# A change to a kernel

A Trainium2 kernel in raw Bass. Each change is traced through the code before it is run; then its result is given, and at the end why.

## The inputs

From the reference program:

~~~python
kernel_name = 'mk_xattn_ffn_d1_seqx_r4_da0f9e'
~~~

The reference program's inputs, by name, type and shape:

~~~text
x: float32 [2, 1024, 256]
ctx_1024: float32 [2, 77, 256]
mask_BxSxS2_ik0: int32 [2, 1024, 77]
L0_xattn_Wq: float32 [256, 256]
L0_xattn_bq: float32 [256]
L0_xattn_Wk: float32 [256, 256]
L0_xattn_bk: float32 [256]
L0_xattn_Wv: float32 [256, 256]
L0_xattn_bv: float32 [256]
L0_xattn_Wo: float32 [256, 256]
L0_xattn_bo: float32 [256]
L0_ffn_ln1_g: float32 [256]
L0_ffn_ln1_b: float32 [256]
L0_ffn_attn_w: float32 [256, 256]
L0_ffn_ln2_g: float32 [256]
L0_ffn_ln2_b: float32 [256]
L0_ffn_gate_w: float32 [8, 256]
L0_ffn_gate_proj: float32 [8, 1024, 256]
L0_ffn_up_proj: float32 [8, 1024, 256]
L0_ffn_down_proj: float32 [8, 256, 1024]
~~~

## The kernel

This version passes the check below. Parts that the changes do not touch are left out, as marked.

~~~python
from contextlib import ExitStack
import concourse.bass as bass
from concourse import mybir
F32 = mybir.dt.float32
F32R = mybir.dt.float32r
BF16 = mybir.dt.bfloat16
I32 = mybir.dt.int32
U32 = mybir.dt.uint32
ALU = mybir.AluOpType
ACT = mybir.ActivationFunctionType
AX_X = mybir.AxisListType.X
P = 128
BATCH, SEQ, D, KEYS = 2, 1024, 256, 77
HEADS, HD = 16, 16
KD = D // P
# ... lines 16 to 29 stand in the diff
BLOCKS = FULL_BLOCKS + EXPERTS - 1
USUAL_BLOCKS = FULL_BLOCKS + EXPERTS // 2
SPARE = EXPERTS - 1
# ... lines 33 to 41 left out
EPS = 1e-5
NEG = -1e9
SCALE = 1.0 / HD ** 0.5
def chunk_heads(c):
# ... lines 46 to 51 stand in the diff
    first = np.array([chunk_heads(c)[0] for c in range(CHUNKS)])
    return (head[:, :, None] == first[None, :, None] + np.arange(CHUNK_SLOTS)).astype(np.float32)
PT_ROUNDS = -(-CHUNKS // 4)
SMALL, CONSTS = 4, 8
CHUNK_SLOTS = max(chunk_heads(c)[1] for c in range(CHUNKS))
# ... lines 57 to 67 left out
def number(step):
    return step.unroll * step[0] + step[1]
LN1, XT, QK, PV, PROJ, LN2, MIX, LIST, SCATTER = range(9)
def within(tile, count):
    t = number(tile)
    return not isinstance(t, int) or 0 <= t < count
def wait_count(eng, sem, count):
    if not isinstance(count, int) or count > 0:
        eng.wait_ge(sem, count)
def wait_apart(eng, sem, count, met):
    eng.wait_ge(sem, count)
    eng.sem_inc(met, 1)
def pipeline(eng, body, count, lag, first, unroll=2, begin=0):
# ... lines 81 to 88 left out
def xattn_moe(nc, x, ctx, mask, wqT, wkT, wvT, woT, awT, gwT, columns, bv, bo, slot_rows, experts, out):
    with ExitStack() as stack:
        def sb(name, shape, dt=F32):
            return stack.enter_context(nc.sbuf_tensor(name, shape, dt))
        def sem(name):
            return stack.enter_context(nc.semaphore(name))
        z2_rows = nc.dram_tensor("z2_rows", (TOKENS + P, D), F32).ap()
        acc_rows = nc.dram_tensor("acc_rows", (TOKENS + P, D), F32).ap()
        v_rows = nc.dram_tensor("v_rows", (SCORES, BATCH * VW), F32).ap()
# ... lines 98 to 116 stand in the diff
        shift = [sb(f"shift{i}", [P, 2]) for i in range(4)]
        rows = sb("rows", [P, GATHERS, D])
        xn = rows[:, 0:2, :]
        xnT = sb("xnT", [P, 2, KD, P])
        s_max = sb("s_max", [P, 2, HEADS])
        o_rec = sb("o_rec", [P, 2, HEADS])
        o_sb = sb("o_sb", [P, 2, D])
        z2 = rows[:, 2:4, :]
        tT = sb("tT", [P, 2, KD, P])
        expert_f = sb("expert_f", [P, EXPERTS])
        list_base = sb("list_base", [P, EXPERTS])
        top = sb("top", [P, 2, 8])
        top_i = sb("top_i", [P, 2, 8], U32)
        top_f = sb("top_f", [P, 2, TOPK])
        hot = sb("hot", [P, 2, TOPK, EXPERTS])
        chosen = sb("chosen", [P, 2, EXPERTS], BF16)
        before = sb("before", [P, 2, EXPERTS], BF16)
        place = sb("place", [P, 2, EXPERTS])
# ... lines 135 to 138 left out
        gap = sb("gap", [P, 2, 1])
        e2 = sb("e2", [P, 2, 1])
# ... lines 141 to 144 left out
        J = BLOCKS + 1
# ... lines 146 to 158 left out
        first = sb("first", [1, J])
# ... lines 160 to 177 left out
        y = o_sb
        tiles_only = ExitStack()
        def tile_sb(name, shape):
# ... lines 181 to 187 stand in the diff
        p_sb = tile_sb("p_sb", [P, 2, SCORES])
        pT = tile_sb("pT", [P, 2, CHUNKS, P])
        v_heads = tile_sb("v_heads", [P, HEADS, BATCH, VW])
        v_flat = tile_sb("v_flat", [P, CHUNKS, BATCH, VW])
        slots = tile_sb("slots", [P, CHUNKS, CHUNK_SLOTS])
# ... lines 193 to 195 left out
        wq_sb, wk_sb, wv_sb, wo_sb, aw_sb = (tile_sb(n, [P, KD, D]) for n in ("wq", "wk", "wv", "wo", "aw"))
        xf, z, h = (tile_sb(n, [P, 2, D]) for n in ("xf", "z", "h"))
        qT, oT, uT = (tile_sb(n, [P, 2, KD, P]) for n in ("qT", "oT", "uT"))
# ... lines 199 to 211 left out
        consts = sem("consts")
        sel_step, head_step = sem("sel_step"), sem("head_step")
        ctxT_ps, ctxT_done, k_ps, v_ps, k_done, v_done, v_out, v_in, v_split = (
            sem(n) for n in ("ctxT_ps", "ctxT_done", "k_ps", "v_ps", "k_done", "v_done", "v_out", "v_in", "v_split"))
        ceil_step, ceil_done, xb_done = sem("ceil_step"), sem("ceil_done"), sem("xb_done")
        st = [sem(f"st{i}") for i in range(4)]
        var = [sem(f"var{i}") for i in range(4)]
        eps = [sem(f"eps{i}") for i in range(4)]
        rs = [sem(f"rs{i}") for i in range(4)]
        sh = [sem(f"sh{i}") for i in range(4)]
        xn_done, xnT_ps, xnT_done, q_ps, q_done = (
            sem(n) for n in ("xn_done", "xnT_ps", "xnT_done", "q_ps", "q_done"))
        s_ps, s_done, max_done, sub_done, p_done, pT_ps, pT_done = (
            sem(n) for n in ("s_ps", "s_done", "max_done", "sub_done", "p_done", "pT_ps", "pT_done"))
        o_ps, orec_done, o_done, oT_ps, oT_done, wo_ps, x1_done = (
            sem(n) for n in ("o_ps", "orec_done", "o_done", "oT_ps", "oT_done", "wo_ps", "x1_done"))
        xf_done, z_done, uT_ps, uT_done, aw_ps, h_done, z2_done, tT_ps, tT_done, lg_ps = (
            sem(n) for n in ("xf_done", "z_done", "uT_ps", "uT_done", "aw_ps", "h_done", "z2_done",
                             "tT_ps", "tT_done", "lg_ps"))
        acc_done, acc_out = sem("acc_done"), sem("acc_out")
        z2_out = [sem(f"z2_out{i}") for i in range(2)]
        pad_out, fill_done, fill_out = sem("pad_out"), sem("fill_done"), sem("fill_out")
        top_done, topi_done, topf_done, hot_done, chosen_done, before_done, gap_done, e2_done, rank_ps = (
            sem(n) for n in ("top_done", "topi_done", "topf_done", "hot_done", "chosen_done",
                             "before_done", "gap_done", "e2_done", "rank_ps"))
        place_done, picked_done, esum_done, w1_done, pair_done = (
            sem(n) for n in ("place_done", "picked_done", "esum_done", "w1_done", "pair_done"))
# ... lines 239 to 247 left out
        dve_met, pool_met = sem("dve_met"), sem("pool_met")
# ... lines 249 to 255 left out
        def of(tensor, tile):
            return tensor[:, number(tile)]
# ... lines 258 to 331 left out
        def _(pool):
# ... lines 333 to 335 left out
            nc.gpsimd.memset(ones[:, :], 1.0).then_inc(consts, 1)
            nc.gpsimd.memset(half_neg[:, :], -0.5).then_inc(consts, 1)
            nc.gpsimd.memset(v_heads[:, :, :, HD:VW], 1.0).then_inc(consts, 1)
            nc.gpsimd.memset(before[:, 0, :], 0.0).then_inc(consts, 1)
            pool.wait_ge(sel_step, 3)
            nc.gpsimd.affine_select(out=ident[:, :], in_=ident[:, :], compare_op=ALU.not_equal, fill=1.0,
                                    base=0, pattern=[[-1, P]], channel_multiplier=1).then_inc(consts, 1)
            nc.gpsimd.affine_select(out=below[:, :], in_=below[:, :], compare_op=ALU.is_ge, fill=1.0,
# ... lines 344 to 350 stand in the diff
            nc.gpsimd.iota(tokens[:, :, :], pattern=[[P, TILES], [0, TOPK]], base=0, channel_multiplier=1).then_inc(iota_done, 1)
            nc.gpsimd.memset(fill[:, :, 1], 0).then_inc(iota_done, 1)
            nc.gpsimd.memset(zeros[:, :], 0.0).then_inc(iota_done, 1)
            def add_bias(i):
                pool.wait_ge(x_in[i], 32)
# ... lines 356 to 383 stand in the diff
                    for k in range(TOPK):
# ... lines 385 to 397 stand in the diff
                                                ALU.subtract).then_inc(sub_done, 1)
            pipeline(pool, tiles, TILES, SCATTER, SCATTER)
            def split(slot, expert):
# ... lines 401 to 403 left out
            for par in range(2):
                pool.wait_ge(listed[par], 16 * TOPK * TILES // 2)
                pool.wait_ge(z2_out[par], 16 * TILES // 2)
# ... lines 407 to 447 left out
        def _(act_e):
# ... lines 449 to 451 left out
            act_e.dma_start(slots[:, :, :], slot_rows).then_inc(small_in, 16)
# ... lines 453 to 455 left out
            act_e.wait_ge(small_in, 16 * SMALL)
            def tiles(it):
                t0, t1, t2, t3, t4, t5, t6, t7 = (back(it, lag) for lag in (LN1, XT, QK, PV, PROJ, LN2, MIX, LIST))
                def weights_out(r):
# ... lines 460 to 505 stand in the diff
            def split(slot, expert):
                for k in range(KD):
                    at, cols = k * 2 * INTER, 2 * INTER
                    nc.scalar.activation(weights(split_w, slot, SPLIT, at, cols),
                                         weights(w_raw, slot, WCOLS, at, cols), ACT.Copy).then_inc(gu_hi[k], 1)
            act_e.wait_ge(acc_out, 16 * TILES)
            act_e.wait_ge(raw_ready, 1)
# ... lines 513 to 515 left out
            def experts_(it, only=None):
# ... lines 517 to 533 left out
                if has(a):
                    act_e.wait_ge(tb_ps, number(a) + 1)
                    wait_count(act_e, tbl_done, number(a) - 1)
                    for k in range(KD):
                        nc.scalar.activation(tbT[:, a.par, k, :], bank[6][:, k * P:(k + 1) * P], ACT.Identity,
                                             bias=vecs[:, b2_c, k:k + 1], scale=vecs[:, g2_c, k:k + 1]).then_inc(tb_done, 1)
# ... lines 540 to 542 left out
        def _(dve):
            dve.wait_ge(iota_done, 6)
            nc.vector.tensor_scalar(fill[:, :, 0], fill[:, :, 0], P - 1, TOKENS, ALU.bitwise_and, ALU.bitwise_or).then_inc(fill_done, 1)
# ... lines 546 to 555 stand in the diff
                nc.vector.tensor_scalar(shift[norm][:, par:par + 1], mv[norm][:, par, 0:1], rstd[norm][:, par:par + 1], -1.0,
                                        ALU.mult, ALU.mult).then_inc(sh[norm], 1)
            def norm_apply(norm, dst, src, t, done):
                dve.wait_ge(rs[norm], number(t) + 1)
                nc.vector.tensor_scalar(dst, src, mv[norm][:, t[1], 0:1], rstd[norm][:, t[1]:t[1] + 1],
# ... lines 561 to 566 stand in the diff
                        if number(t0) == SCATTER:
# ... lines 568 to 621 stand in the diff
                    nc.vector.tensor_tensor(hot[:, par, :, :], expert_f[:, :].unsqueeze(1).to_broadcast([P, TOPK, EXPERTS]),
# ... lines 623 to 670 stand in the diff
                    wait_count(dve, listed[par], 16 * TOPK * t7[0])
                    weight = pair[:, par, :, :].bitcast(F32)
                    dve.wait_ge(esum_done, n)
                    nc.vector.reciprocal(weight[:, 0, 1:2], e_sum[:, par, :]).then_inc(w1_done, 1)
                    dve.wait_ge(picked_done, n)
                    with nc.allow_low_precision(reason="one of eight is not 0: a whole number under 2^24"):
                        nc.vector.tensor_reduce(pos[:, par, :], picked[:, par, :, :], AX_X, ALU.add)
# ... lines 678 to 683 stand in the diff
            dve.wait_ge(consts, CONSTS)
            dve.wait_ge(v_ps, 1)
            for b in range(BATCH):
# ... lines 687 to 703 stand in the diff
            nc.vector.tensor_scalar(ceil_f[:, :, :], mask_i, 0.0, 3e38, ALU.not_equal, ALU.mult).then_inc(ceil_step, 1)
            dve.wait_ge(ceil_step, 1)
            nc.vector.tensor_scalar(ceil_f[:, :, :], ceil_f[:, :, :], NEG / SCALE, None, ALU.add).then_inc(ceil_step, 1)
            dve.wait_ge(ceil_step, 2)
# ... lines 708 to 710 left out
            nc.vector.tensor_scalar(over[0:1, 0, :], steps[0:1, 0:TILES], float(P), None, ALU.mult).then_inc(router_const, 1)
# ... lines 712 to 807 left out
        def _(pe):
# ... lines 809 to 828 left out
            def tiles(it):
                t1, t2, t3, t4, t5, t6, t7 = (back(it, lag) for lag in (XT, QK, PV, PROJ, LN2, MIX, LIST))
                def transposed(dst, src):
                    for k in range(KD):
                        done = nc.tensor.transpose(dst[:, k * P:(k + 1) * P], src[:, k * P:(k + 1) * P], ident[:, :])
                    return done
                def row_product(dst, rows_T, w):
                    for k in range(KD):
                        done = nc.tensor.matmul(dst, rows_T[:, k, :], w[:, k, :], start=k == 0, stop=k == KD - 1)
                    return done
# ... lines 839 to 936 stand in the diff
            nc.tensor.matmul(bank[0][:, 0:EXPERTS], ones[:, :], before[:, 0, :], start=True, stop=True).then_inc(cnt_ps, 1)
            pe.wait_ge(place_done, TILES)
            pe.wait_ge(tab_done, 1)
            def three_products(dst, hi, lo, parity, at, cols, first, last):
# ... lines 941 to 953 left out
            def experts_(it, only=None):
# ... lines 955 to 980 left out
                if has(c):
# ... lines 982 to 988 left out
                    last.then_inc(y_ps, 1)
            pipeline(pe, experts_, USUAL_BLOCKS, 2, 4, GATHERS)
            blocks_behind(pe, experts_, 2)
_INS = ["x", "ctx", "mask", "wqT", "wkT", "wvT", "woT", "awT", "gwT", "columns", "bv", "bo", "slot_rows", "experts"]
def kernel(**inputs):
    import numpy as np
    import concourse.bacc as bacc
# ... lines 996 to 1010 stand in the diff
    arrays, args = {}, []
    for name in _INS:
        v = np.ascontiguousarray(laid[name])
# ... lines 1014 to 1019 left out
~~~

## The check

Each version is built for the chip and then run in the instruction-level simulator with its race detector on. The run must end, and the outputs must be finite and agree with the reference within bounds. A version can fail by a data race, a semaphore race, a deadlock, NaN or inf, wrong values, a read of memory that it has not written, or a refusal by the build. The simulator fills memory that was never written with NaN and refuses most reads of bytes that still belong to an earlier tile. The race detector takes semaphore waits and drains, with what follows from them, as order. Queue order serves between TensorE's matmuls and transposes, except in the row-tile case below; on another engine it does not order a compute instruction's write after an earlier compute instruction's read, whatever the distance. It also counts as data races, when nothing orders them, two engines on one PSUM bank and 32-partition quadrant, reads included; two matmuls from different row tiles of one tiling mode into one bank and quadrant; and two Pool instructions in which different Q7 cores both read or both write the same 16 partitions, the cores being counted from each operand's start partition. A wait on an engine's compute instruction covers its earlier compute instructions. Most reads of SBUF or PSUM bytes last written under another tensor's name are refused, padding included.

## Change 1, to the kernel above

~~~diff
--- before.py
+++ after.py
@@ -16,14 +16,16 @@
 TOKENS = BATCH * SEQ
 TILES = TOKENS // P
 HALF_HEADS = HEADS // KD
-BANK_HEADS = 512 // KEYS
+ROW_GROUPS, PAIR = 4, 2
+STRIP = P // ROW_GROUPS
+BANK_HEADS = KD * PAIR
 SCORES = HEADS * KEYS
-FULL_BANKS = HEADS // BANK_HEADS
-FULL_HEADS = FULL_BANKS * BANK_HEADS
-RANKS_AT = (HEADS - FULL_HEADS) * KEYS
+BANK_SCORES = BANK_HEADS * KEYS
+PART_BANKS = ROW_GROUPS // 2
+PART_HEADS = PART_BANKS * BANK_HEADS
 CHUNKS = -(-SCORES // P)
-LOGITS_AT = HEADS * (HD + 1)
 VW = HD + 1
+LOGITS_AT = HEADS * VW
 EXPERTS, INTER, TOPK = 8, 1024, 2
 IC = INTER // P
 FULL_BLOCKS = TOKENS * TOPK // P
@@ -46,6 +48,11 @@
     width = min(P, SCORES - c * P)
     first = c * P // KEYS
     return first, (c * P + width - 1) // KEYS - first + 1
+def head_columns():
+    import numpy as np
+    r, m, q = np.meshgrid(np.arange(ROW_GROUPS), np.arange(KD), np.arange(PAIR), indexing="ij")
+    head = (m * HALF_HEADS + r * PAIR + q).reshape(-1)
+    return (head[:, None] * HD + np.arange(HD)[None, :]).reshape(-1)
 def slot_rows():
     import numpy as np
     head = (np.arange(CHUNKS)[None, :] * P + np.arange(P)[:, None]) // KEYS
@@ -98,19 +105,20 @@
         lists = nc.dram_tensor("lists", (LIST_ROWS, 2), I32).ap()
         psum = stack.enter_context(nc.psum_tensor("psum", [P, 8, 512], F32))
         bank = [psum[:, i, :] for i in range(8)]
+        o_bank, h_bank, qx_bank, proj_bank = bank[4], bank[5][:, 0:D], bank[6], bank[7][:, 0:D]
+        ranks_ps = bank[ROW_GROUPS - 1][:, BANK_SCORES:BANK_SCORES + EXPERTS]
         ident = sb("ident", [P, P])
         below = sb("below", [P, P], BF16)
         ones = sb("ones", [P, P], BF16)
         half_neg = sb("half_neg", [P, 1])
-        head_of = sb("head_of", [P, HALF_HEADS])
-        row_i = sb("row_i", [P, HALF_HEADS], I32)
-        row_f = sb("row_f", [P, HALF_HEADS])
+        head_of = sb("head_of", [P, PAIR])
+        row_i = sb("row_i", [P, PAIR], I32)
         gw_sb = sb("gw", [P, KD, EXPERTS])
         vecs = sb("vecs", [P, 6, KD])
         bq_c, bk_c, g1_c, b1_c, g2_c, b2_c = range(6)
         bv_sb = sb("bv", [P, D])
         bo_sb = sb("bo", [P, D])
-        stats = sb("stats", [P, 2, 6])
+        stats = sb("stats", [P, 4, 6])
         mv = [sb(f"mv{i}", [P, 2, 2]) for i in range(4)]
         var_eps = [sb(f"var_eps{i}", [P, 2]) for i in range(4)]
         rstd = [sb(f"rstd{i}", [P, 2]) for i in range(4)]
@@ -181,7 +189,7 @@
             return tiles_only.enter_context(nc.sbuf_tensor(name, shape, F32))
         x1_sb = tile_sb("x1_sb", [P, TILES, D])
         x_sb = tile_sb("x_sb", [P, TILES, D])
-        k_diag = tile_sb("k_diag", [P, BATCH, KD, HALF_HEADS, KEYS])
+        k_pair = tile_sb("k_pair", [P, BATCH, KD, PAIR, KEYS])
         ceil_f = tile_sb("ceil_f", [P, TILES, KEYS])
         mask_i = ceil_f[:, :, :].bitcast(I32)
         s_sb = tile_sb("s_sb", [P, 2, SCORES])
@@ -344,7 +352,7 @@
                                     base=0, pattern=[[-1, P]], channel_multiplier=1).then_inc(consts, 1)
             nc.gpsimd.affine_select(out=upto[:, :, :], in_=upto[:, :, :], compare_op=ALU.is_ge, fill=0.0,
                                     base=0, pattern=[[1, EXPERTS], [-1, EXPERTS]], channel_multiplier=0).then_inc(consts, 1)
-            nc.gpsimd.iota(row_i[:, :], pattern=[[-HD, HALF_HEADS]], base=0, channel_multiplier=1).then_inc(consts, 1)
+            nc.gpsimd.iota(row_i[:, :], pattern=[[-HD, PAIR]], base=HD, channel_multiplier=1).then_inc(consts, 1)
             nc.gpsimd.iota(expert_i[:, :], pattern=[[1, EXPERTS]], base=0, channel_multiplier=0).then_inc(iota_done, 1)
             nc.gpsimd.iota(steps_i[:, :], pattern=[[1, J]], base=0, channel_multiplier=0).then_inc(iota_done, 1)
             nc.gpsimd.iota(fill[:, :, 0], pattern=[[1, LIST_COLS]], base=0, channel_multiplier=LIST_COLS).then_inc(iota_done, 1)
@@ -356,28 +364,37 @@
                 nc.gpsimd.tensor_tensor(x1_sb[:, 4 * i:4 * i + 4, :], x_sb[:, 4 * i:4 * i + 4, :],
                                         bo_sb[:, :].unsqueeze(1).to_broadcast([P, 4, D]), ALU.add).then_inc(xb_done, 1)
             pool.wait_ge(small_in, 16 * SMALL)
-            def inverse_root(norm, t, used=None):
+            def root_ready(norm, t):
+                par = t[1]
+                wait_apart(pool, var[norm], number(t) + 1, pool_met)
+                nc.gpsimd.tensor_scalar(var_eps[norm][:, par:par + 1], mv[norm][:, par, 1:2], EPS, None, ALU.add).then_inc(eps[norm], 1)
+            def root(norm, t, used=None):
                 par = t[1]
                 if used is not None:
                     wait_count(pool, used, number(t) - 1)
-                wait_apart(pool, var[norm], number(t) + 1, pool_met)
-                nc.gpsimd.tensor_scalar(var_eps[norm][:, par:par + 1], mv[norm][:, par, 1:2], EPS, None, ALU.add).then_inc(eps[norm], 1)
                 pool.wait_ge(eps[norm], number(t) + 1)
                 nc.gpsimd.tensor_tensor(rstd[norm][:, par:par + 1], var_eps[norm][:, par:par + 1], half_neg[:, :], ALU.pow).then_inc(rs[norm], 1)
             def tiles(it):
                 t0, t2, t5, t6, t8 = (back(it, lag) for lag in (LN1, QK, LN2, MIX, SCATTER))
+                if within(t5, TILES):
+                    root_ready(1, t5)
+                    root(1, t5)
+                if within(t6, TILES):
+                    pool.wait_ge(h_done, number(t6) + 1)
+                    nc.gpsimd.tensor_tensor(of(x_sb, t6), of(x1_sb, t6), h[:, t6[1], :], ALU.add).then_inc(acc_done, 1)
+                    root_ready(3, t6)
+                    root(3, t6)
                 if within(t0, TILES):
-                    inverse_root(0, t0, xn_done)
+                    root_ready(0, t0)
+                if within(t5, TILES):
+                    root_ready(2, t5)
+                    root(2, t5, z_done)
+                if within(t0, TILES):
+                    root(0, t0, xn_done)
                     if isinstance(number(t0), int) and number(t0) < 4:
                         add_bias(number(t0))
                     if isinstance(number(t0), int) and number(t0) == SCATTER - 1:
                         pool.wait_ge(fill_out, 16)
-                if within(t5, TILES):
-                    inverse_root(1, t5)
-                if within(t6, TILES):
-                    inverse_root(3, t6)
-                if within(t5, TILES):
-                    inverse_root(2, t5, z_done)
                 if within(t8, TILES):
                     par = t8[1]
                     wait_apart(pool, pair_done, number(t8) + 1, pool_met)
@@ -385,13 +402,10 @@
                         nc.gpsimd.indirect_dma_start(
                             lists, bass.IndirectOffsetOnAxis(ap=pos[:, par, k:k + 1], axis=0),
                             pair[:, par, k, :], None, bounds_check=LIST_ROWS - 1).then_inc(listed[par], 16)
-                if within(t6, TILES):
-                    pool.wait_ge(h_done, number(t6) + 1)
-                    nc.gpsimd.tensor_tensor(of(x_sb, t6), of(x1_sb, t6), h[:, t6[1], :], ALU.add).then_inc(acc_done, 1)
                 if within(t2, TILES):
                     par = t2[1]
                     s3 = s_sb[:, par, :].rearrange("p (h k) -> p h k", h=HEADS)
-                    for part, (h0, h1) in enumerate(((0, FULL_HEADS), (FULL_HEADS, HEADS))):
+                    for part, (h0, h1) in enumerate(((0, PART_HEADS), (PART_HEADS, HEADS))):
                         pool.wait_ge(max_done, 2 * number(t2) + part + 1)
                         nc.gpsimd.tensor_tensor(s3[:, h0:h1, :], s3[:, h0:h1, :],
                                                 s_max[:, par, h0:h1].unsqueeze(2).to_broadcast([P, h1 - h0, KEYS]),
@@ -460,46 +474,44 @@
                     c0 = 4 * r
                     n = min(4, CHUNKS - c0)
                     act_e.wait_ge(pT_ps, PT_ROUNDS * number(t3) + r + 1)
-                    nc.scalar.activation(pT[:, t3[1], c0:c0 + n, :], bank[4 + r % 2][:, 0:n * P], ACT.Copy).then_inc(pT_done, 1)
+                    nc.scalar.activation(pT[:, t3[1], c0:c0 + n, :], bank[r][:, 0:n * P], ACT.Copy).then_inc(pT_done, 1)
                 def norm_apply(norm, dst, src, t, done):
                     act_e.wait_ge(sh[norm], number(t) + 1)
                     nc.scalar.activation(dst, src, ACT.Identity, bias=shift[norm][:, t[1]:t[1] + 1],
                                          scale=rstd[norm][:, t[1]:t[1] + 1]).then_inc(done, 1)
-                if within(t2, TILES):
-                    act_e.wait_ge(q_ps, number(t2) + 1)
-                    for m in range(KD):
-                        nc.scalar.activation(qT[:, t2[1], m, :], bank[6][:, m * P:(m + 1) * P], ACT.Identity,
-                                             bias=vecs[:, bq_c, m:m + 1]).then_inc(q_done, 1)
-                if within(t3, TILES):
-                    weights_out(0)
-                    weights_out(1)
                 if within(t7, TILES):
                     act_e.wait_ge(gap_done, number(t7) + 1)
                     nc.scalar.activation(e2[:, t7[1], :], gap[:, t7[1], :], ACT.Exp).then_inc(e2_done, 1)
-                if within(t5, TILES):
-                    norm_apply(2, z[:, t5[1], :], xf[:, t5[1], :], t5, z_done)
+                if within(t1, TILES):
+                    act_e.wait_ge(xnT_ps, number(t1) + 1)
+                    nc.scalar.activation(xnT[:, t1[1], :, :], qx_bank[:, 0:D], ACT.Copy).then_inc(xnT_done, 1)
                 if within(t4, TILES):
                     act_e.wait_ge(oT_ps, number(t4) + 1)
-                    nc.scalar.activation(oT[:, t4[1], :, :], bank[7][:, 0:D], ACT.Copy).then_inc(oT_done, 1)
-                if within(t1, TILES):
-                    act_e.wait_ge(xnT_ps, number(t1) + 1)
-                    nc.scalar.activation(xnT[:, t1[1], :, :], bank[6][:, 0:D], ACT.Copy).then_inc(xnT_done, 1)
-                if within(t3, TILES):
-                    weights_out(2)
+                    nc.scalar.activation(oT[:, t4[1], :, :], proj_bank, ACT.Copy).then_inc(oT_done, 1)
+                if within(t5, TILES):
+                    norm_apply(2, z[:, t5[1], :], xf[:, t5[1], :], t5, z_done)
                 if within(t6, TILES):
                     act_e.wait_ge(tT_ps, number(t6) + 1)
                     for k in range(KD):
-                        nc.scalar.activation(tT[:, t6[1], k, :], bank[3][:, k * P:(k + 1) * P], ACT.Identity,
+                        nc.scalar.activation(tT[:, t6[1], k, :], o_bank[:, k * P:(k + 1) * P], ACT.Identity,
                                              bias=vecs[:, b2_c, k:k + 1], scale=vecs[:, g2_c, k:k + 1]).then_inc(tT_done, 1)
                 if within(t5, TILES):
                     act_e.wait_ge(uT_ps, number(t5) + 1)
                     for k in range(KD):
-                        nc.scalar.activation(uT[:, t5[1], k, :], bank[5][:, k * P:(k + 1) * P], ACT.Identity,
+                        nc.scalar.activation(uT[:, t5[1], k, :], h_bank[:, k * P:(k + 1) * P], ACT.Identity,
                                              bias=vecs[:, b1_c, k:k + 1], scale=vecs[:, g1_c, k:k + 1]).then_inc(uT_done, 1)
+                if within(t3, TILES):
+                    for r in range(PT_ROUNDS):
+                        weights_out(r)
                 if within(t0, TILES):
                     norm_apply(0, xn[:, t0[1], :], of(x_sb, t0), t0, xn_done)
+                if within(t1, TILES):
+                    act_e.wait_ge(q_ps, number(t1) + 1)
+                    for m in range(KD):
+                        nc.scalar.activation(qT[:, t1[1], m, :], qx_bank[:, m * P:(m + 1) * P], ACT.Identity,
+                                             bias=vecs[:, bq_c, m:m + 1]).then_inc(q_done, 1)
                 if within(t2, TILES):
-                    for part, (c0, c1) in enumerate(((0, FULL_HEADS * KEYS), (FULL_HEADS * KEYS, SCORES))):
+                    for part, (c0, c1) in enumerate(((0, PART_HEADS * KEYS), (PART_HEADS * KEYS, SCORES))):
                         act_e.wait_ge(sub_done, 2 * number(t2) + part + 1)
                         nc.scalar.activation(p_sb[:, t2[1], c0:c1], s_sb[:, t2[1], c0:c1], ACT.Exp, scale=SCALE).then_inc(p_done, 1)
             pipeline(act_e, tiles, TILES, LIST, SCATTER)
@@ -546,10 +558,10 @@
             dve.wait_ge(ctxT_ps, 1)
             nc.vector.tensor_copy(ctxT[:, :, :, :], bank[0][:, 0:KD * BATCH * KEYS]).then_inc(ctxT_done, 1)
             def norm_stats(norm, src, t):
-                nc.vector.bn_stats(stats[:, t[1], :], src).then_inc(st[norm], 1)
+                nc.vector.bn_stats(stats[:, norm, :], src).then_inc(st[norm], 1)
             def norm_moments(norm, t):
                 wait_apart(dve, st[norm], number(t) + 1, dve_met)
-                nc.vector.bn_aggr(mv[norm][:, t[1], :], stats[:, t[1], :]).then_inc(var[norm], 1)
+                nc.vector.bn_aggr(mv[norm][:, t[1], :], stats[:, norm, :]).then_inc(var[norm], 1)
             def norm_shift(norm, t):
                 par = t[1]
                 dve.wait_ge(rs[norm], number(t) + 1)
@@ -561,6 +573,22 @@
                                         ALU.subtract, ALU.mult).then_inc(done, 1)
             def tiles(it):
                 t0, t2, t4, t5, t6, t7 = (back(it, lag) for lag in (LN1, QK, PROJ, LN2, MIX, LIST))
+                def scores_out(part):
+                    g0, g1 = part * PART_BANKS, (part + 1) * PART_BANKS
+                    s3 = s_sb[:, t2[1], g0 * BANK_SCORES:g1 * BANK_SCORES].rearrange("p (g s k) -> p g s k", g=PART_BANKS, s=BANK_HEADS)
+                    nc.vector.tensor_tensor(
+                        s3, psum[:, g0:g1, 0:BANK_SCORES].rearrange("p g (s k) -> p g s k", s=BANK_HEADS),
+                        of(ceil_f, t2).unsqueeze(1).unsqueeze(1).to_broadcast([P, PART_BANKS, BANK_HEADS, KEYS]), ALU.min).then_inc(s_done, 1)
+                def maxima(part):
+                    h0, h1 = part * PART_HEADS, (part + 1) * PART_HEADS
+                    s3 = s_sb[:, t2[1], :].rearrange("p (h k) -> p h k", h=HEADS)
+                    dve.wait_ge(s_done, 2 * number(t2) + part + 1)
+                    nc.vector.reduce_max(s_max[:, t2[1], h0:h1], s3[:, h0:h1, :], AX_X).then_inc(max_done, 1)
+                if within(t5, TILES):
+                    if isinstance(number(t5), int) and number(t5) == 0:
+                        dve.wait_ge(xb_done, 4)
+                    dve.wait_ge(wo_ps, number(t5) + 1)
+                    nc.vector.tensor_tensor(of(x1_sb, t5), proj_bank, of(x1_sb, t5), ALU.add).then_inc(x1_done, 1)
                 if within(t0, TILES):
                     if isinstance(number(t0), int):
                         dve.wait_ge(x_in[number(t0) // 4], 32)
@@ -568,54 +596,19 @@
                             dve.wait_ge(x_in[3], 32)
                     norm_stats(0, of(x_sb, t0), t0)
                 if within(t5, TILES):
-                    if isinstance(number(t5), int) and number(t5) == 0:
-                        dve.wait_ge(xb_done, 4)
-                    dve.wait_ge(wo_ps, number(t5) + 1)
-                    nc.vector.tensor_tensor(of(x1_sb, t5), bank[7][:, 0:D], of(x1_sb, t5), ALU.add).then_inc(x1_done, 1)
-                if within(t0, TILES):
-                    norm_moments(0, t0)
-                if within(t5, TILES):
                     wait_apart(dve, x1_done, number(t5) + 1, dve_met)
                     norm_stats(1, of(x1_sb, t5), t5)
-                    norm_moments(1, t5)
-                if within(t0, TILES):
-                    norm_shift(0, t0)
                 if within(t6, TILES):
                     dve.wait_ge(aw_ps, number(t6) + 1)
                     wait_count(dve, acc_done, number(t6) - 1)
-                    nc.vector.tensor_tensor(h[:, t6[1], :], bank[5][:, 0:D], xf[:, t6[1], :], ALU.add).then_inc(h_done, 1)
+                    nc.vector.tensor_tensor(h[:, t6[1], :], h_bank, xf[:, t6[1], :], ALU.add).then_inc(h_done, 1)
+                if within(t5, TILES):
+                    norm_moments(1, t5)
+                if within(t6, TILES):
                     dve.wait_ge(h_done, number(t6) + 1)
                     norm_stats(3, h[:, t6[1], :], t6)
-                    norm_moments(3, t6)
-                if within(t4, TILES):
-                    par = t4[1]
-                    dve.wait_ge(o_ps, number(t4) + 1)
-                    o3 = bank[3][:, 0:HEADS * VW].rearrange("p (h v) -> p h v", h=HEADS)
-                    nc.vector.reciprocal(o_rec[:, par, :], o3[:, :, HD]).then_inc(orec_done, 1)
-                if within(t5, TILES):
-                    norm_apply(1, xf[:, t5[1], :], of(x1_sb, t5), t5, xf_done)
-                if within(t4, TILES):
-                    dve.wait_ge(orec_done, number(t4) + 1)
-                    nc.vector.tensor_tensor(o_sb[:, t4[1], :].rearrange("p (h d) -> p h d", h=HEADS), o3[:, :, 0:HD],
-                                            o_rec[:, t4[1], :].unsqueeze(2).to_broadcast([P, HEADS, HD]), ALU.mult).then_inc(o_done, 1)
-                if within(t5, TILES):
-                    dve.wait_ge(xf_done, number(t5) + 1)
-                    norm_stats(2, xf[:, t5[1], :], t5)
                 if within(t7, TILES):
                     par, n = t7[1], number(t7) + 1
-                    logits = bank[3][:, LOGITS_AT:LOGITS_AT + EXPERTS]
-                    wait_apart(dve, lg_ps, n, dve_met)
-                    nc.vector.max(top[:, par, :], logits).then_inc(top_done, 1)
-                if within(t5, TILES):
-                    norm_moments(2, t5)
-                if within(t7, TILES):
-                    wait_apart(dve, top_done, n, dve_met)
-                    nc.vector.max_index(top_i[:, par, :], top[:, par, :], logits).then_inc(topi_done, 1)
-                    nc.vector.tensor_tensor(gap[:, par, :], top[:, par, 1:2], top[:, par, 0:1], ALU.subtract).then_inc(gap_done, 1)
-                if within(t6, TILES):
-                    wait_count(dve, z2_out[t6[1]], 16 * t6[0])
-                    norm_apply(3, z2[:, t6[1], :], h[:, t6[1], :], t6, z2_done)
-                if within(t7, TILES):
                     dve.wait_ge(topi_done, n)
                     nc.vector.tensor_copy(top_f[:, par, :], top_i[:, par, 0:TOPK]).then_inc(topf_done, 1)
                     dve.wait_ge(topf_done, n)
@@ -623,48 +616,47 @@
                                             top_f[:, par, :].unsqueeze(2).to_broadcast([P, TOPK, EXPERTS]), ALU.is_equal).then_inc(hot_done, 1)
                     dve.wait_ge(hot_done, n)
                     nc.vector.tensor_tensor(chosen[:, par, :], hot[:, par, 0, :], hot[:, par, 1, :], ALU.add).then_inc(chosen_done, 1)
-                if within(t5, TILES):
-                    norm_shift(2, t5)
-                if within(t7, TILES):
                     dve.wait_ge(chosen_done, n)
                     nc.vector.tensor_tensor(before[:, 1 - par, :], before[:, par, :], chosen[:, par, :], ALU.add).then_inc(before_done, 1)
-                def scores_out(part):
-                    s3 = s_sb[:, t2[1], :].rearrange("p (h k) -> p h k", h=HEADS)
-                    if part == 0:
-                        nc.vector.tensor_tensor(
-                            s3[:, 0:FULL_HEADS, :].rearrange("p (g s) k -> p g s k", g=FULL_BANKS),
-                            psum[:, 0:FULL_BANKS, 0:BANK_HEADS * KEYS].rearrange("p g (s k) -> p g s k", s=BANK_HEADS),
-                            of(ceil_f, t2).unsqueeze(1).unsqueeze(1).to_broadcast([P, FULL_BANKS, BANK_HEADS, KEYS]), ALU.min).then_inc(s_done, 1)
-                    else:
-                        rest = HEADS - FULL_HEADS
-                        nc.vector.tensor_tensor(
-                            s3[:, FULL_HEADS:HEADS, :], psum[:, FULL_BANKS, 0:rest * KEYS].rearrange("p (s k) -> p s k", s=rest),
-                            of(ceil_f, t2).unsqueeze(1).to_broadcast([P, rest, KEYS]), ALU.min).then_inc(s_done, 1)
-                def maxima(part):
-                    h0, h1 = ((0, FULL_HEADS), (FULL_HEADS, HEADS))[part]
-                    s3 = s_sb[:, t2[1], :].rearrange("p (h k) -> p h k", h=HEADS)
-                    dve.wait_ge(s_done, 2 * number(t2) + part + 1)
-                    nc.vector.reduce_max(s_max[:, t2[1], h0:h1], s3[:, h0:h1, :], AX_X).then_inc(max_done, 1)
+                if within(t5, TILES):
+                    norm_apply(1, xf[:, t5[1], :], of(x1_sb, t5), t5, xf_done)
+                if within(t6, TILES):
+                    norm_moments(3, t6)
+                if within(t0, TILES):
+                    norm_moments(0, t0)
+                if within(t5, TILES):
+                    dve.wait_ge(xf_done, number(t5) + 1)
+                    norm_stats(2, xf[:, t5[1], :], t5)
+                if within(t4, TILES):
+                    par = t4[1]
+                    dve.wait_ge(o_ps, number(t4) + 1)
+                    o3 = o_bank[:, 0:HEADS * VW].rearrange("p (h v) -> p h v", h=HEADS)
+                    nc.vector.reciprocal(o_rec[:, par, :], o3[:, :, HD]).then_inc(orec_done, 1)
+                if within(t5, TILES):
+                    norm_moments(2, t5)
+                if within(t4, TILES):
+                    dve.wait_ge(orec_done, number(t4) + 1)
+                    nc.vector.tensor_tensor(o_sb[:, t4[1], :].rearrange("p (h d) -> p h d", h=HEADS), o3[:, :, 0:HD],
+                                            o_rec[:, t4[1], :].unsqueeze(2).to_broadcast([P, HEADS, HD]), ALU.mult).then_inc(o_done, 1)
+                if within(t6, TILES):
+                    wait_count(dve, z2_out[t6[1]], 16 * t6[0])
+                    norm_apply(3, z2[:, t6[1], :], h[:, t6[1], :], t6, z2_done)
                 if within(t2, TILES):
-                    dve.wait_ge(s_ps, 2 * number(t2) + 1)
+                    dve.wait_ge(s_ps, number(t2) + 1)
                     wait_count(dve, p_done, 2 * number(t2) - 2)
                     scores_out(0)
+                if within(t5, TILES):
+                    norm_shift(2, t5)
                 if within(t2, TILES):
+                    scores_out(1)
                     maxima(0)
-                if within(t2, TILES):
-                    dve.wait_ge(s_ps, 2 * number(t2) + 2)
-                    if within(t7, TILES):
-                        dve.wait_ge(rank_ps, n)
-                    scores_out(1)
+                    maxima(1)
                 if within(t7, TILES):
                     par = t7[1]
                     dve.wait_ge(rank_ps, n)
-                    nc.vector.tensor_tensor(place[:, par, :], bank[FULL_BANKS][:, RANKS_AT:RANKS_AT + EXPERTS], list_base[:, :], ALU.add).then_inc(place_done, 1)
+                    nc.vector.tensor_tensor(place[:, par, :], ranks_ps, list_base[:, :], ALU.add).then_inc(place_done, 1)
                     dve.wait_ge(e2_done, n)
                     nc.vector.tensor_scalar(e_sum[:, par, :], e2[:, par, :], 1.0, None, ALU.add).then_inc(esum_done, 1)
-                if within(t2, TILES):
-                    maxima(1)
-                if within(t7, TILES):
                     dve.wait_ge(place_done, n)
                     nc.vector.tensor_tensor(picked[:, par, :, :], hot[:, par, :, :],
                                             place[:, par, :].unsqueeze(1).to_broadcast([P, TOPK, EXPERTS]), ALU.mult).then_inc(picked_done, 1)
@@ -678,6 +670,16 @@
                     nc.vector.tensor_copy(pair[:, par, :, 0], of(tokens, t7))
                     dve.wait_ge(w1_done, n)
                     nc.vector.tensor_tensor(weight[:, 1, 1:2], weight[:, 0, 1:2], e2[:, par, :], ALU.mult).then_inc(pair_done, 1)
+                if within(t0, TILES):
+                    norm_shift(0, t0)
+                if within(t6, TILES):
+                    pick, m = t6[1], number(t6) + 1
+                    logits = o_bank[:, LOGITS_AT:LOGITS_AT + EXPERTS]
+                    wait_apart(dve, lg_ps, m, dve_met)
+                    nc.vector.max(top[:, pick, :], logits).then_inc(top_done, 1)
+                    wait_apart(dve, top_done, m, dve_met)
+                    nc.vector.max_index(top_i[:, pick, :], top[:, pick, :], logits).then_inc(topi_done, 1)
+                    nc.vector.tensor_tensor(gap[:, pick, :], top[:, pick, 1:2], top[:, pick, 0:1], ALU.subtract).then_inc(gap_done, 1)
             for i in range(QK):
                 tiles(Step(0, i, 2))
             dve.wait_ge(small_in, 16 * SMALL)
@@ -687,17 +689,14 @@
                 nc.vector.tensor_tensor(v_heads[0:KEYS, :, b, 0:HD],
                                         bank[2 + b][0:KEYS, 0:D].rearrange("p (h d) -> p h d", h=HEADS),
                                         bv_sb[0:KEYS, :].rearrange("p (h d) -> p h d", h=HEADS), ALU.add).then_inc(v_done, 1)
-            nc.vector.tensor_copy(row_f[:, :], row_i[:, :]).then_inc(head_step, 1)
+            nc.vector.tensor_scalar(row_i[:, :], row_i[:, :], HD.bit_length() - 1, 1, ALU.logical_shift_right, ALU.bitwise_and).then_inc(head_step, 1)
             dve.wait_ge(head_step, 1)
-            nc.vector.tensor_scalar(head_of[:, :], row_f[:, :], float(HD), None, ALU.is_lt).then_inc(head_step, 1)
-            nc.vector.tensor_scalar(row_f[:, :], row_f[:, :], 0.0, None, ALU.is_ge).then_inc(head_step, 1)
-            dve.wait_ge(head_step, 3)
-            nc.vector.tensor_tensor(head_of[:, :], head_of[:, :], row_f[:, :], ALU.mult).then_inc(head_step, 1)
-            dve.wait_ge(head_step, 4)
+            nc.vector.tensor_copy(head_of[:, :], row_i[:, :]).then_inc(head_step, 1)
+            dve.wait_ge(head_step, 2)
             dve.wait_ge(k_ps, 1)
             for m in range(KD):
-                for q in range(HALF_HEADS):
-                    nc.vector.tensor_scalar(k_diag[:, :, m, q, :],
+                for q in range(PAIR):
+                    nc.vector.tensor_scalar(k_pair[:, :, m, q, :],
                                             bank[1][:, m * BATCH * KEYS:(m + 1) * BATCH * KEYS].rearrange("p (b k) -> p b k", b=BATCH),
                                             vecs[:, bk_c, m:m + 1], head_of[:, q:q + 1], ALU.add, ALU.mult).then_inc(k_done, 1)
             dve.wait_ge(mask_in, 32)
@@ -839,98 +838,92 @@
                 def weights_T(r):
                     for c in range(4 * r, min(4 * r + 4, CHUNKS)):
                         w = min(P, SCORES - c * P)
-                        done = nc.tensor.transpose(bank[4 + r % 2][0:w, (c - 4 * r) * P:(c - 4 * r + 1) * P],
+                        done = nc.tensor.transpose(bank[r][0:w, (c - 4 * r) * P:(c - 4 * r + 1) * P],
                                                    p_sb[:, t3[1], c * P:c * P + w], ident[:, :])
                     return done
                 def weighted_values(c0, c1):
                     for c in range(c0, c1):
                         w = min(P, SCORES - c * P)
                         first, heads = chunk_heads(c)
-                        done = nc.tensor.matmul(bank[3][:, first * VW:(first + heads) * VW], pT[0:w, t3[1], c, :],
+                        done = nc.tensor.matmul(o_bank[:, first * VW:(first + heads) * VW], pT[0:w, t3[1], c, :],
                                                 v_chunks[0:w, c, t3[1], 0:heads, :].rearrange("p s v -> p (s v)"),
                                                 start=c == 0, stop=c == CHUNKS - 1, skip_group_check=True)
                     return done
-                if within(t2, TILES):
-                    pe.wait_ge(xnT_done, number(t2) + 1)
-                    for m in range(KD):
-                        for k in range(KD):
-                            last = nc.tensor.matmul(bank[6][:, m * P:(m + 1) * P], wq_sb[:, k, m * P:(m + 1) * P],
-                                                    xnT[:, t2[1], k, :], start=k == 0, stop=k == KD - 1)
-                    last.then_inc(q_ps, 1)
-                if within(t3, TILES):
-                    pe.wait_ge(p_done, 2 * number(t3) + 2)
-                    wait_count(pe, pT_done, PT_ROUNDS * number(t3))
-                    weights_T(0).then_inc(pT_ps, 1)
-                    if within(t6, TILES):
-                        pe.wait_ge(h_done, number(t6) + 1)
-                    weights_T(1).then_inc(pT_ps, 1)
+                if within(t1, TILES):
+                    pe.wait_ge(xn_done, number(t1) + 1)
+                    wait_count(pe, q_done, KD * number(t1))
+                    transposed(qx_bank, xn[:, t1[1], :]).then_inc(xnT_ps, 1)
                 if within(t2, TILES):
                     n, par = number(t2), t2[1]
                     if isinstance(n, int) and n == 0:
-                        pe.wait_ge(k_done, HEADS)
-                        pe.wait_ge(ceil_step, 2)
-                    pe.wait_ge(q_done, KD * (n + 1))
-                    wait_count(pe, s_done, 2 * n)
+                        pe.wait_ge(k_done, KD * PAIR)
+                        pe.wait_ge(v_done, BATCH)
                     if within(t7, TILES):
                         wait_count(pe, place_done, number(t7))
-                    for g in range(-(-HEADS // BANK_HEADS)):
-                        for m in range(KD):
-                            h0 = max(g * BANK_HEADS, m * HALF_HEADS)
-                            h1 = min((g + 1) * BANK_HEADS, (m + 1) * HALF_HEADS, HEADS)
-                            if h0 < h1:
-                                last = nc.tensor.matmul(
-                                    bank[g][:, (h0 - g * BANK_HEADS) * KEYS:(h1 - g * BANK_HEADS) * KEYS], qT[:, par, m, :],
-                                    k_diag[:, par, m, h0 - m * HALF_HEADS:h1 - m * HALF_HEADS, :].rearrange("p q k -> p (q k)"),
-                                    start=True, stop=True)
-                        if g >= FULL_BANKS - 1:
-                            last.then_inc(s_ps, 1)
+                    wait_count(pe, s_done, 2 * n)
+                    wait_count(pe, pT_done, PT_ROUNDS * (n - 1))
+                    for m in range(KD):
+                        pe.wait_ge(q_done, KD * n + m + 1)
+                        for r in range(ROW_GROUPS):
+                            last = nc.tensor.matmul(bank[r][:, m * PAIR * KEYS:(m + 1) * PAIR * KEYS],
+                                                    qT[r * STRIP:(r + 1) * STRIP, par, m, :],
+                                                    k_pair[r * STRIP:(r + 1) * STRIP, par, m, :, :].rearrange("p q k -> p (q k)"),
+                                                    start=True, stop=True)
+                    last.then_inc(s_ps, 1)
                 if within(t4, TILES):
                     pe.wait_ge(o_done, number(t4) + 1)
                     wait_count(pe, x1_done, number(t4))
-                    transposed(bank[7], o_sb[:, t4[1], :]).then_inc(oT_ps, 1)
+                    transposed(proj_bank, o_sb[:, t4[1], :]).then_inc(oT_ps, 1)
+                if within(t1, TILES):
+                    pe.wait_ge(xnT_done, number(t1) + 1)
+                    for m in range(KD):
+                        for k in range(KD):
+                            last = nc.tensor.matmul(qx_bank[:, m * P:(m + 1) * P], wq_sb[:, k, m * P:(m + 1) * P],
+                                                    xnT[:, t1[1], k, :], start=k == 0, stop=k == KD - 1)
+                    last.then_inc(q_ps, 1)
+                if within(t6, TILES):
+                    pe.wait_ge(z2_done, number(t6) + 1)
+                    wait_count(pe, topi_done, number(t6))
+                    transposed(o_bank, z2[:, t6[1], :]).then_inc(tT_ps, 1)
+                if within(t4, TILES):
+                    pe.wait_ge(oT_done, number(t4) + 1)
+                    row_product(proj_bank, oT[:, t4[1], :, :], wo_sb).then_inc(wo_ps, 1)
+                if within(t5, TILES):
+                    pe.wait_ge(z_done, number(t5) + 1)
+                    wait_count(pe, h_done, number(t5))
+                    transposed(h_bank, z[:, t5[1], :]).then_inc(uT_ps, 1)
                 if within(t7, TILES):
                     par = t7[1]
                     pe.wait_ge(chosen_done, number(t7) + 1)
-                    ranks = bank[FULL_BANKS][:, RANKS_AT:RANKS_AT + EXPERTS]
-                    if not within(t2, TILES):
-                        wait_count(pe, place_done, number(t7))
-                        pe.wait_ge(s_done, 2 * TILES)
-                    nc.tensor.matmul(ranks, below[:, :], chosen[:, par, :], start=True, stop=False)
-                    nc.tensor.matmul(ranks, ones[:, :], before[:, par, :], start=False, stop=True).then_inc(rank_ps, 1)
-                if within(t1, TILES):
-                    pe.wait_ge(xn_done, number(t1) + 1)
-                    transposed(bank[6], xn[:, t1[1], :]).then_inc(xnT_ps, 1)
+                    wait_count(pe, place_done, number(t7))
+                    if within(t2, TILES):
+                        pe.wait_ge(s_done, 2 * number(t2) + 2)
+                    nc.tensor.matmul(ranks_ps, below[:, :], chosen[:, par, :], start=True, stop=False)
+                    nc.tensor.matmul(ranks_ps, ones[:, :], before[:, par, :], start=False, stop=True).then_inc(rank_ps, 1)
                 if within(t3, TILES):
-                    pe.wait_ge(pT_done, PT_ROUNDS * number(t3) + 1)
-                    weights_T(2).then_inc(pT_ps, 1)
-                if within(t6, TILES):
-                    pe.wait_ge(z2_done, number(t6) + 1)
-                    if within(t7, TILES):
-                        pe.wait_ge(topi_done, number(t7) + 1)
-                    transposed(bank[3], z2[:, t6[1], :]).then_inc(tT_ps, 1)
-                if within(t4, TILES):
-                    pe.wait_ge(oT_done, number(t4) + 1)
-                    row_product(bank[7][:, 0:D], oT[:, t4[1], :, :], wo_sb).then_inc(wo_ps, 1)
-                if within(t5, TILES):
-                    pe.wait_ge(z_done, number(t5) + 1)
-                    wait_count(pe, h_done, number(t5))
-                    if within(t3, TILES):
-                        pe.wait_ge(pT_done, PT_ROUNDS * number(t3) + 2)
-                    transposed(bank[5], z[:, t5[1], :]).then_inc(uT_ps, 1)
+                    pe.wait_ge(p_done, 2 * number(t3) + 2)
+                    if within(t2, TILES):
+                        pe.wait_ge(s_done, 2 * number(t2) + 2)
+                    weights_T(0).then_inc(pT_ps, 1)
                 if within(t6, TILES):
                     pe.wait_ge(tT_done, KD * (number(t6) + 1))
-                    row_product(bank[3][:, LOGITS_AT:LOGITS_AT + EXPERTS], tT[:, t6[1], :, :], gw_sb).then_inc(lg_ps, 1)
+                    row_product(o_bank[:, LOGITS_AT:LOGITS_AT + EXPERTS], tT[:, t6[1], :, :], gw_sb).then_inc(lg_ps, 1)
                 if within(t3, TILES):
+                    weights_T(1).then_inc(pT_ps, 1)
+                if within(t5, TILES):
+                    pe.wait_ge(uT_done, KD * (number(t5) + 1))
+                    row_product(h_bank, uT[:, t5[1], :, :], aw_sb).then_inc(aw_ps, 1)
+                if within(t3, TILES):
+                    weights_T(2).then_inc(pT_ps, 1)
                     n, par = number(t3), t3[1]
                     if isinstance(n, int) and n == 0:
                         pe.wait_ge(v_split, 2 * BATCH)
+                    if within(t6, TILES):
+                        pe.wait_ge(topi_done, number(t6) + 1)
+                    pe.wait_ge(pT_done, PT_ROUNDS * n + 2)
+                    weighted_values(0, 2 * 4)
                     pe.wait_ge(pT_done, PT_ROUNDS * (n + 1))
-                    weighted_values(0, CHUNKS // 2)
-                if within(t5, TILES):
-                    pe.wait_ge(uT_done, KD * (number(t5) + 1))
-                    row_product(bank[5][:, 0:D], uT[:, t5[1], :, :], aw_sb).then_inc(aw_ps, 1)
-                if within(t3, TILES):
-                    weighted_values(CHUNKS // 2, CHUNKS).then_inc(o_ps, 1)
+                    weighted_values(2 * 4, CHUNKS).then_inc(o_ps, 1)
             pipeline(pe, tiles, TILES, LIST, SCATTER)
             pe.wait_ge(s_done, 2 * TILES)
             pe.wait_ge(before_done, TILES)
@@ -996,15 +989,16 @@
     from concourse.bass_utils import run_bass_kernel_spmd
     a = {k: np.asarray(v) for k, v in inputs.items()}
     per_column = ["L0_xattn_bq", "L0_xattn_bk", "L0_ffn_ln1_g", "L0_ffn_ln1_b", "L0_ffn_ln2_g", "L0_ffn_ln2_b"]
+    by_strip = head_columns()
     gate_up = np.stack([a["L0_ffn_gate_proj"], a["L0_ffn_up_proj"]], axis=1)
     gate_up = gate_up.reshape(EXPERTS, 2, INTER, KD, P).transpose(0, 4, 3, 1, 2).reshape(EXPERTS, P, KD * 2 * INTER)
     down = a["L0_ffn_down_proj"].reshape(EXPERTS, D, IC, P).transpose(0, 3, 2, 1).reshape(EXPERTS, P, IC * D)
     laid = {
         "x": a["x"], "ctx": a["ctx_1024"], "mask": a["mask_BxSxS2_ik0"],
-        "wqT": a["L0_xattn_Wq"].T, "wkT": a["L0_xattn_Wk"].T, "wvT": a["L0_xattn_Wv"].T,
-        "woT": a["L0_xattn_Wo"].T, "awT": a["L0_ffn_attn_w"].T, "gwT": a["L0_ffn_gate_w"].T,
+        "wqT": a["L0_xattn_Wq"].T, "wkT": a["L0_xattn_Wk"].T, "wvT": a["L0_xattn_Wv"].T[:, by_strip],
+        "woT": a["L0_xattn_Wo"].T[by_strip, :], "awT": a["L0_ffn_attn_w"].T, "gwT": a["L0_ffn_gate_w"].T,
         "columns": np.stack([a[n].reshape(KD, P).T for n in per_column], axis=1),
-        "bv": a["L0_xattn_bv"], "bo": a["L0_xattn_bo"], "slot_rows": slot_rows(),
+        "bv": a["L0_xattn_bv"][by_strip], "bo": a["L0_xattn_bo"], "slot_rows": slot_rows(),
         "experts": np.concatenate([gate_up, down], axis=2),
     }
     nc = bacc.Bacc("TRN2", target_bir_lowering=False, num_devices=1)
~~~

### Trace

1. The hunks in order.
- Constants: four row groups, PAIR=2, STRIP=32, BANK_HEADS=4, BANK_SCORES=308, PART_HEADS=8. CHUNKS=10 and PT_ROUNDS=3 stay.
- `head_columns`: a head permutation.
- Bank names: `o_bank`=4, `h_bank`=5, `qx_bank`=6, `proj_bank`=7, `ranks_ps`=bank 3 columns 308:316. `head_of` and `row_i` become two wide, `row_f` goes, `stats` is [P,4,6].
- `k_diag` becomes `k_pair`. The `row_i` iota has base HD.
- Pool: `inverse_root` is split and reordered; the x1+h addition moves up.
- ACT: reordered; pT read from banks 0-2; q moves to t1.
- DVE: `stats` indexed by norm, whole body reordered, score parts are banks 0-1 and 2-3, top-2 moves to t6.
- DVE setup: `head_of` by shift and mask, four `k_done` increments.
- PE: row-tiled scores, one `s_ps` per tile, reordered body and waits.
- Host: Wv columns, bv and Wo rows permuted.

2. Head mapping. A feature of Q sits at m*128+p, so strip r of chunk m holds heads 8m+2r and 8m+2r+1. Scores land in bank r at (2m+q)*77, so position is 4r+2m+q, which is the (r,m,q) order of `head_columns`. Wv columns and bv take that order, and Wo rows undo it. For the mask, `row_i`=16+p-16q; `HD.bit_length() - 1`=4; bit 0 after the shift is 1 for q=0 when p//16 is even, and for q=1 when odd. Values agree.

3. Setup order. The shift increments `head_step` to 1, which is awaited; the copy makes it 2, awaited before `k_pair`. The integer shift and mask run in raw-bit mode, as the `fill` instruction's two bitwise ops do. `k_done` totals KD*PAIR=4, and PE waits for 4 and for `v_done` 2 before the first scores enter banks 0-3. All of `k_pair` is written: two batches, m 0-1, q 0-1.

4. Row tiles. Do two row tiles share a bank? Each matmul writes `bank[r]` from partitions 32r, so row group r meets only bank r, and m=0 and m=1 are one row tile on disjoint columns. The Trainium skill (TensorE) allows starts 0/32/64/96 and states matmuls complete in program order, so `s_ps` on the last one suffices. `start=True` at m=1 clears bits only; nothing accumulates there, so m=0's values stay.

5. Banks 0-2 are now shared by scores and transposes. Scores n wait for `s_done` 2n and `pT_done` 3(n-1). At trip i, n=i-2, and the preceding trip's t3 was n-2, whose rounds end at 3(n-1). `weights_T(0)` waits for `s_done` 2*number(t2)+2. At trip 18 t2 is out, but trip 17 waited for `s_done` 32 and for all pT rounds of tile 14. No collision remains.

6. Unwritten PSUM? `weights_out(2)` copies 256 columns of bank 2 on 128 partitions, while chunk 9 writes only 80 rows (1232-1152). The remainder, rows 80:128, columns 128:256, was written by scores, which cover columns 0:308 on every partition. The read is of written, finite bytes, and the matmul takes only `pT[0:w]`.

7. Bank 3. Ranks wait for `s_done` of the current t2 and `place_done` number(t7); the next scores wait for `place_done` number(t7), counted one trip later. At trip 18 and after, scores are finished. The two rank matmuls have no other bank-3 writer between them.

8. Bank 4. At t4, PE waits for `o_done`, so DVE has left the bank before z2 is transposed into it. z2 also waits for `topi_done` number(t6). Logits follow `tT_done`; `weighted_values` waits for `topi_done` number(t6)+1, covering both reads of the logits. Its first part uses chunks 0-7 after `pT_done` 3n+2, exactly rounds 0 and 1. Trips 20-21 have no t4, but trip 19 waited for the last `o_done`.

9. Banks 5, 6, 7. z's transpose waits for `h_done` number(t5), equal to number(t6)+1; aw follows `uT_done`. xn's transpose waits for `q_done` KD*number(t1); q follows `xnT_done`. o's transpose waits for `x1_done` number(t4), the x1 of the current t5; Wo follows `oT_done`. Every pairing has a semaphore.

10. `stats[:, norm, :]` has lost its parity. Is the next bn_stats ordered after the last bn_aggr, given that DVE order does not order a write after a read? bn_aggr raises `var`, Pool turns it into `eps` and `rs`, and DVE waits for `rs[norm]` each trip: `norm_apply` for 1 and 3, `norm_shift` for 0 and 2. All fall before the next tile's bn_stats, tile 1 in the DVE prologue included.

11. Other reuse on DVE. `top` at tile t: max_index of t-2 is covered by the `topi_done` wait, and gap's read by `e2_done`, which follows `gap_done` through ACT. `before` is written without its own wait; its previous tile's write and the read of `chosen` precede the `place_done` DVE waits for, and PE's read precedes `rank_ps`. ranks(t) reads `before[par]`, written before the `chosen_done` it awaits. For `s_sb`, `p_done` 2n-2 covers Pool and ACT.

12. Pool and ACT reuse. `rstd` of norm 0 waits for `xn_done` and of norm 2 for `z_done`; norms 1 and 3 are read by DVE only, before the `var` that Pool awaits. qT: `q_ps` follows the scores of t1-2.

13. Is there a cycle in a full trip? PE scores need only earlier `q_done`, `s_done`, `pT_done`. DVE reaches o_done through rs[1], which Pool gives first. Scores part 0 precedes `norm_shift(2)`, whose rs[2] needs var[0], var[3], var[2], all before it in DVE order. ACT then gives z, tT, uT. PE's order oT, q, z2, Wo, z, ranks, pT round 0, logits, round 1, aw, round 2 meets ACT's order without reversal; ranks need `s_done`, whose part 1 comes right after `norm_shift(2)` in DVE order. DVE's `lg_ps` comes after `rank_ps`, and PE raises it before waiting for topi. No cycle.

14. Drain. The count matmul writes bank 0 after every `pT_done`; `place_done` 16 covers DVE's reads of banks 3, 4 and 5. The DVE loop call is left out.

15. Weighing. Nothing met fails. The riskiest access is the transposes and scores sharing banks 0-2, closed by `wait_count(pe, pT_done, PT_ROUNDS * (n - 1))` and the `s_done` wait before `weights_T(0)`. The residual doubt is an unseen line or a builder limit on row tiles at partition 96. The forecast is a pass.

Verdict before the run: it passes the check (chance of passing: 83 in 100).

### Result

The version passed the check. It also gave the right result on a Trainium2 chip.

## Why change 1 passed

A near version read memory that it had not written, or went out of bounds:

~~~text
RuntimeError: Attempt to read data for sbuf tensor e2 (id: 53) accessed memory that's uninitialized
~~~

From that version to this one:

~~~diff
--- before.py
+++ after.py
@@ -119,5 +119,5 @@
         bv_sb = sb("bv", [P, D])
         bo_sb = sb("bo", [P, D])
-        stats = sb("stats", [P, 2, 6])
+        stats = sb("stats", [P, 4, 6])
         mv = [sb(f"mv{i}", [P, 2, 2]) for i in range(4)]
         var_eps = [sb(f"var_eps{i}", [P, 2]) for i in range(4)]
@@ -559,8 +559,8 @@
             nc.vector.tensor_copy(ctxT[:, :, :, :], bank[0][:, 0:KD * BATCH * KEYS]).then_inc(ctxT_done, 1)
             def norm_stats(norm, src, t):
-                nc.vector.bn_stats(stats[:, t[1], :], src).then_inc(st[norm], 1)
+                nc.vector.bn_stats(stats[:, norm, :], src).then_inc(st[norm], 1)
             def norm_moments(norm, t):
                 wait_apart(dve, st[norm], number(t) + 1, dve_met)
-                nc.vector.bn_aggr(mv[norm][:, t[1], :], stats[:, t[1], :]).then_inc(var[norm], 1)
+                nc.vector.bn_aggr(mv[norm][:, t[1], :], stats[:, norm, :]).then_inc(var[norm], 1)
             def norm_shift(norm, t):
                 par = t[1]
@@ -653,4 +653,5 @@
                     maxima(1)
                 if within(t7, TILES):
+                    par = t7[1]
                     dve.wait_ge(rank_ps, n)
                     nc.vector.tensor_tensor(place[:, par, :], ranks_ps, list_base[:, :], ALU.add).then_inc(place_done, 1)
~~~

The easiest break is a stale `par` in the DVE body. The change moves `par = t4[1]` below the first t7 block, so the block that writes `place` must set `par = t7[1]` again. That line was there before, when the t4 block stood earlier; now it is needed.

Without it, at the first t7 trip t7 is tile 0 and t4 is tile 3, so `par` is 1. ACT has written only slot 0 of `e2`, through `e2[:, t7[1], :]`, and `e_sum` reads `e2[:, par, :]` in slot 1. The semaphore is met, but the slot is the wrong one. The message names a read of uninitialized `e2`, which fits: of the printed reads of `e2`, the one that forms `e_sum` comes first. The rule comes from the code's Python scoping and the message.

The other differing lines guard a second risk. t0 and t6 have the same parity, and `norm_stats(3, h[:, t6[1], :], t6)` now runs before `norm_moments(0, t0)`. With `stats[:, t[1], :]` norm 0 would aggregate h's statistics; `stats[:, norm, :]` separates them. That outcome alone was not run.

The trace in hindsight. The forecast was right. Steps 5 and 10 carry most of it, but no step tested `par`, the fault that the near version met. Step 10 asked only whether `stats[:, norm, :]` is reused too early, and missed that indexing by norm keeps `norm_stats(3, ...)` from overwriting norm 0.

Step 13 is false in "PE scores need only earlier `q_done`, `s_done`, `pT_done`": they also wait for `place_done` number(t7), and for tile 0 `k_done` 4 and `v_done` 2. That `place_done` comes from the trip before, so no cycle follows.

Step 14 leaves the DVE loop call as left out. The result settles the doubt about row tiles starting at partition 96, on the chip as well.

To carry over. When blocks of a software-pipelined body are reordered, recheck every shared Python variable such as `par` at each use, and recheck that scratch indexed by parity is not shared by two stages of equal parity whose write and read now interleave.
